# A change to a kernel

A Trainium2 kernel in Tile for eight cores. Each change is traced through the code before it is run; then its result is given, and at the end why.

## The inputs

From the reference program:

~~~python
kernel_name = 'mk_perceiver_d1_seqx_r2_d1a2cd'
~~~

The reference program's inputs, by name, type and shape, before any split over the cores:

~~~text
x: bfloat16 [8, 128, 512]
ctx_1024: bfloat16 [8, 2048, 512]
L0_xattn_Wq: bfloat16 [512, 512]
L0_xattn_Wk: bfloat16 [512, 512]
L0_xattn_Wv: bfloat16 [512, 512]
L0_xattn_Wo: bfloat16 [512, 512]
L0_attn_key: bfloat16 [1024, 2, 512]
L0_attn_value: bfloat16 [1024, 2, 512]
L0_attn_in_w: bfloat16 [1536, 512]
L0_attn_in_b: bfloat16 [1536]
L0_attn_out_w: bfloat16 [512, 512]
L0_attn_out_b: bfloat16 [512]
L0_ffn_router_w: bfloat16 [8, 512]
L0_ffn_w1: bfloat16 [8, 512, 2048]
L0_ffn_w2: bfloat16 [8, 2048, 512]
~~~

## The kernel

This version passes the check below.

~~~python
from concourse import mybir
import concourse.bass as bass
from concourse.masks import make_identity
from concourse.kernels.custom_comms.mesh import (
    tile_mesh_allgather_device,
    tile_mesh_einops_device,
)
G8 = [list(range(8))]
BF = mybir.dt.bfloat16
F32 = mybir.dt.float32
F16 = mybir.dt.float16
I32 = mybir.dt.int32
U32 = mybir.dt.uint32
AF = mybir.ActivationFunctionType
OP = mybir.AluOpType
AX = mybir.AxisListType
CORES = ("core_a", "core_b", "hbm")
RND = 1536.0
EPS = 1e-5
CAP = 321
ISQ = 1.0 / (32.0 ** 0.5)
SLOTS = [(0, 128), (128, 128), (256, 65)]
def input_shard_spec():
    return {
        "x": (CORES, None, None),
        "ctx_1024": (CORES, None, None),
        "L0_ffn_w1": (CORES, None, None),
        "L0_ffn_w2": (CORES, None, None),
    }
PIECES = [(0, 256), (256, 256)]
def layer_norm(nc, sb, x, out, cst, tag, parts=1):
    w = 512 // parts
    st = sb.tile([128, parts, 6], F32, name="ln_st_" + tag)
    mv = sb.tile([128, 2], F32, name="ln_mv_" + tag)
    lv = sb.tile([128, 1], F32, name="ln_lv_" + tag)
    rs = sb.tile([128, 1], F32, name="ln_rs_" + tag)
    for i in range(parts):
        nc.vector.bn_stats(st[:, i, :], x[:, i * w : (i + 1) * w])
    nc.vector.bn_aggr(mv[:], st[:])
    nc.scalar.activation(lv[:], mv[:, 1:2], AF.Ln, bias=cst["eps"][:])
    nc.scalar.activation(rs[:], lv[:], AF.Exp, scale=-0.5)
    nc.vector.tensor_scalar(out=out, in0=x, scalar1=mv[:, 0:1], scalar2=rs[:], op0=OP.subtract, op1=OP.mult)
def all_max(tc, sb, ps, m, cols, cst, tag, warm=None):
    nc = tc.nc
    n, k = m.shape[1], len(cols)
    ag = sb.tile([128, 8, n], F32, name="gm_ag_" + tag)
    tile_mesh_allgather_device(tc, ag[:], m[:], "R p f -> S p R f", replica_groups=G8)
    mr = sb.tile([128, k], F32, name="gm_mr_" + tag)
    dg = sb.tile([128, k, 128], F32, name="gm_dg_" + tag)
    pb = ps.tile([128, k, 128], F32, name="gm_pb_" + tag, tag="tiny", bufs=1)
    for i, (a, b) in enumerate(cols):
        nc.vector.tensor_reduce(out=mr[:, i : i + 1], in_=ag[:, :, a:b], op=OP.max, axis=AX.XY)
    for i in range(k):
        nc.vector.tensor_scalar(out=dg[:, i, :], in0=cst["identf"][:], scalar1=mr[:, i : i + 1], scalar2=None, op0=OP.mult)
        nc.tensor.matmul(pb[:, i, :], lhsT=cst["ones128"][:], rhs=dg[:, i, :], start=True, stop=True)
    return pb
def keep_warm(nc, ps_tile, cst, n):
    for _ in range(n):
        nc.tensor.matmul(ps_tile, lhsT=cst["warm"][:, 0:128], rhs=cst["warm"][:, 0:128], start=True, stop=True, skip_group_check=True)
def constants(nc, cp):
    c = {}
    nc.scalar.preload_act_table_set("natural_log_exp_and_others")
    c["eps"] = cp.tile([128, 1], F32, name="eps")
    nc.vector.memset(c["eps"][:], EPS)
    c["rnd"] = cp.tile([128, 1], F32, name="rnd")
    nc.vector.memset(c["rnd"][:], RND)
    c["warm"] = cp.tile([128, 512], BF, name="warm")
    nc.vector.memset(c["warm"][:], 0.0)
    c["identf"] = cp.tile([128, 128], F32, name="identf")
    make_identity(nc, c["identf"][:])
    c["ident"] = cp.tile([128, 128], BF, name="ident")
    nc.vector.tensor_copy(c["ident"][:], c["identf"][:])
    c["ones128"] = cp.tile([128, 128], F32, name="ones128")
    nc.gpsimd.memset(c["ones128"][:], 1.0)
    c["ones1"] = cp.tile([1, 128], BF, name="ones1")
    nc.vector.memset(c["ones1"][:], 1.0)
    c["ones32"] = cp.tile([128, 32], BF, name="ones32")
    nc.vector.memset(c["ones32"][:], 1.0)
    c["one8"] = cp.tile([128, 8], F32, name="one8")
    nc.vector.memset(c["one8"][:], 1.0)
    mi = cp.tile([128, 128], I32, name="mask_i")
    nc.gpsimd.iota(mi[:], pattern=[[-1, 128]], base=128, channel_multiplier=1)
    nc.vector.tensor_single_scalar(out=mi[:], in_=mi[:], scalar=3, op=OP.bitwise_and)
    mf = cp.tile([128, 128], F32, name="mask_f")
    nc.vector.tensor_copy(mf[:], mi[:])
    c["mk"] = cp.tile([128, 128], BF, name="mk")
    c["mq"] = cp.tile([128, 128], BF, name="mq")
    nc.vector.memset(c["mk"][:], 0.0)
    nc.vector.memset(c["mq"][:], 0.0)
    nc.vector.tensor_scalar(out=c["mk"][0:4, :], in0=mf[0:4, :], scalar1=0.0, scalar2=None, op0=OP.is_equal)
    nc.vector.tensor_scalar(out=c["mq"][0:4, :], in0=mf[0:4, :], scalar1=0.0, scalar2=1e30, op0=OP.is_equal, op1=OP.mult)
    nc.vector.memset(c["mk"][32:33, :], 1.0)
    nc.vector.memset(c["mq"][32:33, :], -1e30)
    kr = cp.tile([128, 128], F32, name="keyrow")
    nc.gpsimd.iota(kr[:], pattern=[[4, 4], [16, 8], [1, 4]], base=0, channel_multiplier=0, allow_small_or_imprecise_dtypes=True)
    kd = cp.tile([128, 128], F32, name="keydiag")
    nc.vector.tensor_mul(kd[:], kr[:], c["identf"][:])
    kc = cp.tile([128, 1], F32, name="keycol")
    nc.vector.reduce_sum(kc[:], kd[:], axis=AX.X)
    c["before"] = cp.tile([128, 128], BF, name="before")
    nc.vector.tensor_scalar(out=c["before"][:], in0=kr[:], scalar1=kc[:], scalar2=None, op0=OP.is_gt)
    c["slot"] = cp.tile([128, CAP], BF, name="slotiota")
    nc.gpsimd.iota(c["slot"][:], pattern=[[1, CAP]], base=-160, channel_multiplier=0, allow_small_or_imprecise_dtypes=True)
    c["iota8"] = cp.tile([128, 8], F32, name="iota8")
    nc.gpsimd.iota(c["iota8"][:], pattern=[[1, 8]], base=0, channel_multiplier=0, allow_small_or_imprecise_dtypes=True)
    return c
def load_inputs(tc, ins, kp, sb, pid):
    nc = tc.nc
    t = {}
    def plain(name, shape, src, pool, eng=nc.sync):
        t[name] = pool.tile(shape, BF, name=name)
        eng.dma_start(out=t[name][:], in_=src)
    def trans(name, src, rows, parts, pool):
        t[name] = pool.tile([128, 4, rows], BF, name=name)
        n = rows // parts
        for i in range(parts):
            nc.sync.dma_start_transpose(out=t[name][:, :, i * n : (i + 1) * n], in_=src[i * n : (i + 1) * n, :])
    ctx = ins["ctx_1024"][0]
    plain("x", [128, 512], ins["x"][0], kp, nc.scalar)
    trans("ctxT0", ctx[0:256, :], 256, 1, sb)
    trans("WkT", ins["L0_xattn_Wk"][:, :], 512, 1, sb)
    trans("ctxT1", ctx[256:512, :], 256, 1, sb)
    trans("WvT", ins["L0_xattn_Wv"][:, :], 512, 1, sb)
    trans("WqT", ins["L0_xattn_Wq"][:, :], 512, 1, sb)
    for c in range(1, 4):
        trans("ctxT%d" % (2 * c), ctx[512 * c : 512 * c + 256, :], 256, 1, sb)
        trans("ctxT%d" % (2 * c + 1), ctx[512 * c + 256 : 512 * c + 512, :], 256, 1, sb)
    trans("WoT", ins["L0_xattn_Wo"][:, :], 512, 1, sb)
    plain("rw", [8, 512], ins["L0_ffn_router_w"][:, :], kp)
    plain("ib", [1, 1536], ins["L0_attn_in_b"][:].unsqueeze(0), kp)
    plain("ob", [1, 512], ins["L0_attn_out_b"][:].unsqueeze(0), kp)
    t["wn"] = sb.tile([128, 2, 512], BF, name="wn")
    in_w, out_w = ins["L0_attn_in_w"], ins["L0_attn_out_w"]
    nc.scalar.dma_start(out=t["wn"][:, 0, :], in_=in_w[bass.ds(pid * 128, 128), :])
    nc.scalar.dma_start(out=t["wn"][0:64, 1, :], in_=in_w[bass.ds(pid * 64 + 1024, 64), :])
    nc.scalar.dma_start(out=t["wn"][64:128, 1, :], in_=out_w[bass.ds(pid * 64, 64), :])
    plain("w1", [128, 4, 2048], ins["L0_ffn_w1"][0].rearrange("(k p) f -> p k f", p=128), kp)
    plain("w2", [128, 16, 512], ins["L0_ffn_w2"][0].rearrange("(k p) f -> p k f", p=128), kp)
    return t
def cross_attention(tc, t, kp, sb, ps, cst, x1):
    nc = tc.nc
    W = Weights(tc, t, kp, sb, ps, cst)
    PE = mybir.EngineType.PE
    KT = [sb.tile([128, 4, 256], BF, name="KT%d" % c) for c in range(8)]
    V = [sb.tile([128, 512], BF, name="V%d" % i) for i in range(16)]
    QT = sb.tile([128, 4, 128], BF, name="QT")
    O = ps.tile([128, 4, 128], F32, name="O")
    den = ps.tile([128, 512], F32, name="den")
    PT, A = {}, {}
    rwT = kp.tile([128, 4, 8], BF, name="rwT")
    xn = sb.tile([128, 512], BF, name="xn")
    layer_norm(nc, sb, t["x"][:], xn[:], cst, "a")
    def k_group(c, gs):
        p = ps.tile([128, 512], F32, name="pk", tag="pj", bufs=2)
        for i, g in enumerate(gs):
            for e in range(4):
                nc.tensor.matmul(p[:, i * 256 : (i + 1) * 256], lhsT=t["WkT"][:, e, g * 128 : (g + 1) * 128], rhs=t["ctxT%d" % c][:, e, :], start=(e == 0), stop=(e == 3))
        nc.vector.tensor_copy(KT[c][:, gs[0] : gs[-1] + 1, :], p[:].rearrange("p (g k) -> p g k", g=len(gs)))
    def v_group(i):
        p = ps.tile([128, 512], F32, name="pv", tag="pj", bufs=2)
        o = (i % 2) * 128
        for e in range(4):
            nc.tensor.matmul(p[:], lhsT=t["ctxT%d" % (i // 2)][:, e, o : o + 128], rhs=t["WvT"][:, e, :], start=(e == 0), stop=(e == 3))
        nc.vector.tensor_copy(V[i][:], p[:])
    def scores(i):
        S = ps.tile([128, 4, 512], F32, name="S")
        o = (i % 2) * 128
        for g in range(4):
            for j in range(4):
                r = slice(32 * j, 32 * j + 32)
                nc.tensor.matmul(S[:, j, g * 128 : (g + 1) * 128], lhsT=KT[i // 2][r, g, o : o + 128], rhs=QT[r, g, :], start=True, stop=True)
        P = sb.tile([128, 4, 512], BF, name="P", bufs=6)
        nc.scalar.activation(P[:], S[:], AF.Exp, scale=ISQ)
        PT[i] = P
        if i % 2 and i < 14:
            A[i // 2] = sb.tile([128, 4, 512], BF, name="A", bufs=3)
            nc.vector.tensor_tensor(out=A[i // 2][:], in0=PT[i - 1][:], in1=P[:], op=OP.add)
    def row_sum(src, first, last):
        for j in range(4):
            nc.tensor.matmul(den[32 * j : 32 * j + 32, :], lhsT=cst["ones32"][:], rhs=src[:, j, :], start=first, stop=last, skip_group_check=True)
    def av(i):
        P = PT[i]
        for g in range(4):
            for j in range(4):
                h = g * 4 + j
                nc.tensor.matmul(O[32 * j : 32 * j + 32, g, :], lhsT=V[i][:, 32 * h : 32 * h + 32], rhs=P[:, j, g * 128 : (g + 1) * 128],
                                 start=(i == 0 and g == 0), stop=(i == 15), skip_group_check=True)
        if i >= 14:
            row_sum(P, False, i == 15)
        elif i % 2:
            row_sum(A[i // 2], i == 1, False)
    with tc.manual_schedule(engines={PE}):
        wp = ps.tile([128, 512], F32, name="wp", tag="pj", bufs=2)
        for i in range(10):
            nc.tensor.matmul(wp[:], lhsT=cst["warm"][:, 0:128], rhs=cst["warm"][:], start=True, stop=True)
        k_group(0, (0, 1))
        k_group(0, (2, 3))
        pt = ps.tile([128, 4, 128], BF, name="pt_a", tag="pj", bufs=2)
        for e in range(4):
            nc.tensor.transpose(pt[:, e, :], xn[:, e * 128 : (e + 1) * 128], cst["ident"][:])
        xnT = sb.tile([128, 4, 128], BF, name="xnT")
        nc.vector.tensor_copy(xnT[:], pt[:])
        k_group(1, (0, 1))
        k_group(1, (2, 3))
        v_group(0)
        v_group(1)
        pq = ps.tile([128, 4, 128], F32, name="pq", tag="pj", bufs=2)
        for g in range(4):
            for e in range(4):
                nc.tensor.matmul(pq[:, g, :], lhsT=t["WqT"][:, e, g * 128 : (g + 1) * 128], rhs=xnT[:, e, :], start=(e == 0), stop=(e == 3))
        nc.vector.tensor_copy(QT[:], pq[:])
        v_group(2)
        work = [("k", c, gs) for c in range(2, 8) for gs in ((0, 1), (2, 3))]
        order = work[:2]
        for n, k in enumerate(work[2:] + [None] * 3):
            order += [("v", n + 3, None)] + ([k] if k else [])
        done, adone, vdone = 0, 0, 3
        for i in range(16):
            scores(i)
            want = (i + 1) * len(order) // 15 if i < 15 else len(order)
            while adone < min(i, vdone - (1 if i < 14 else 0)):
                av(adone)
                adone += 1
            while done < want:
                kind, n, gs = order[done]
                if kind == "k":
                    k_group(n, gs)
                else:
                    v_group(n)
                    vdone += 1
                done += 1
            if i == 8:
                W.max_exchange()
                prw = ps.tile([128, 4, 8], BF, name="prw", tag="pj", bufs=2)
                for e in range(4):
                    nc.tensor.transpose(prw[:, e, :], t["rw"][:, e * 128 : (e + 1) * 128], cst["ident"][0:8, 0:8])
                nc.vector.tensor_copy(rwT[:], prw[:])
            if i == 10:
                W.quantise()
                W.finish()
        while adone < 16:
            av(adone)
            adone += 1
        wp = ps.tile([128, 512], F32, name="wp", tag="pj", bufs=2)
        keep_warm(nc, wp[:, 0:128], cst, 30)
    lden = sb.tile([128, 512], F32, name="lden")
    rden = sb.tile([128, 512], F32, name="rden")
    nc.scalar.activation(lden[:], den[:], AF.Ln)
    nc.scalar.activation(rden[:], lden[:], AF.Exp, scale=-1.0)
    OT = sb.tile([128, 4, 128], BF, name="OT")
    nc.vector.tensor_tensor(out=OT[:], in0=O[:], in1=rden[:].rearrange("p (g q) -> p g q", g=4), op=OP.mult)
    po = ps.tile([128, 512], F32, name="po", tag="pj", bufs=2)
    for g in range(4):
        nc.tensor.matmul(po[:], lhsT=OT[:, g, :], rhs=t["WoT"][:, g, :], start=(g == 0), stop=(g == 3))
    nc.vector.tensor_tensor(out=x1[:], in0=po[:], in1=t["x"][:], op=OP.add)
    return rwT, W
class Weights:
    def __init__(self, tc, t, kp, sb, ps, cst):
        self.tc, self.t, self.kp, self.sb, self.ps, self.cst = tc, t, kp, sb, ps, cst
        nc = tc.nc
        self.ws = kp.tile([128, 2], F32, name="ws")
        self.wi = kp.tile([128, 2], F32, name="wi")
        self.ws8 = kp.tile([128, 1], F32, name="ws8")
        self.wq = kp.tile([128, 8, 4, 256], BF, name="wq")
        self.brow = kp.tile([1, 1536], BF, name="brow")
    def max_exchange(self):
        nc, sb, t = self.tc.nc, self.sb, self.t
        wm = sb.tile([128, 2], F32, name="wm")
        for a in range(2):
            nc.vector.tensor_reduce(out=wm[:, a : a + 1], in_=t["wn"][:, a, :], op=OP.max, axis=AX.X, apply_absolute_value=True)
        ag = sb.tile([128, 8, 2], F32, name="wm_ag")
        last = ["WkT", "WqT", "WvT", "WoT"] + ["ctxT%d" % c for c in range(8)]
        for k, name in enumerate(last):
            nc.gpsimd.tensor_copy(ag[:, k // 2, k % 2 : k % 2 + 1], t[name][:, 3, -1:])
        tile_mesh_allgather_device(self.tc, ag[:], wm[:], "R p f -> S p R f", replica_groups=G8)
        mr = sb.tile([128, 2], F32, name="wm_mr")
        nc.vector.tensor_reduce(out=mr[:], in_=ag[:].rearrange("p r f -> p f r"), op=OP.max, axis=AX.X)
        dg = sb.tile([128, 2, 128], F32, name="wm_dg")
        for a in range(2):
            nc.vector.tensor_scalar(out=dg[:, a, :], in0=self.cst["identf"][:], scalar1=mr[:, a : a + 1], scalar2=None, op0=OP.mult)
        pb = self.ps.tile([128, 256], F32, name="wm_pb", tag="pj", bufs=2)
        nc.tensor.matmul(pb[:], lhsT=self.cst["ones128"][:], rhs=dg[:].rearrange("p a q -> p (a q)"), start=True, stop=True)
        mx = sb.tile([128, 2], F32, name="wm_mx")
        nc.vector.tensor_reduce(out=mx[:, 0:1], in_=pb[:, 0:192], op=OP.max, axis=AX.X)
        nc.vector.tensor_reduce(out=mx[:, 1:2], in_=pb[:, 192:256], op=OP.max, axis=AX.X)
        nc.vector.tensor_scalar(out=self.ws[:], in0=mx[:], scalar1=1.0 / 127.0, scalar2=1e-8, op0=OP.mult, op1=OP.max)
        nc.vector.reciprocal(self.wi[:], self.ws[:])
        nc.vector.tensor_scalar(out=self.ws8[:], in0=self.ws[:, 0:1], scalar1=1e8, scalar2=None, op0=OP.mult)
    def quantise(self):
        nc, sb, t = self.tc.nc, self.sb, self.t
        pt = self.ps.tile([128, 4, 2, 128], BF, name="wq_pt", tag="pj", bufs=2)
        for a in range(2):
            for e in range(4):
                nc.tensor.transpose(pt[:, e, a, :], t["wn"][:, a, e * 128 : (e + 1) * 128], self.cst["ident"][:])
        h = sb.tile([128, 4, 256], F16, name="wq_h")
        pv = pt[:].rearrange("p e a i -> p e (a i)")
        for a, b, k in ((0, 192, 0), (192, 256, 1)):
            nc.vector.tensor_scalar(out=h[:, :, a:b], in0=pv[:, :, a:b], scalar1=self.wi[:, k : k + 1], scalar2=RND, op0=OP.mult, op1=OP.add)
        self.mine = sb.tile([128, 1024], BF, name="wq_mine")
        nc.vector.tensor_scalar(out=self.mine[:], in0=h[:].rearrange("p e i -> p (e i)"), scalar1=RND + 127.0, scalar2=RND, op0=OP.min, op1=OP.subtract)
        nc.gpsimd.tensor_scalar(out=self.brow[:], in0=t["ib"][:], scalar1=self.wi[0:1, 0:1], scalar2=None, op0=OP.mult)
    def finish(self):
        tile_mesh_allgather_device(self.tc, self.wq[:].rearrange("p r e i -> p r (e i)"), self.mine[:], "R p f -> S p R f", replica_groups=G8)
    def block(self, w, e, g):
        return self.wq[:, 4 * w + g, e, 0:128]
    def whole(self, w, e):
        return self.wq[:, :, e, 64 * w : 64 * w + 64]
def self_attention(tc, t, W, sb, ps, cst, y1, x2):
    nc = tc.nc
    ws, ws8, brow = W.ws, W.ws8, W.brow
    def tiny(name, dt=F32, n=1):
        return sb.tile([128, n], dt, name=name)
    wt = ps.tile([128, 4, 512], F32, name="wt", tag="SH")
    warm = lambda n: keep_warm(nc, wt[:, 0, 0:128], cst, n)
    m1 = tiny("m1", n=3)
    PX = [ps.tile([128, 512], F32, name="px%d" % w, tag="px%d" % w) for w in range(3)]
    warm(8)
    nc.tensor.matmul(PX[2][:], lhsT=cst["ones1"][:], rhs=brow[:, 1024:1536], start=True, stop=False)
    for w in range(2):
        for g in range(4):
            f0 = w * 512 + g * 128
            nc.tensor.matmul(PX[w][:, g * 128 : (g + 1) * 128], lhsT=brow[:, f0 : f0 + 128], rhs=cst["ones1"][:], start=(g == 0), stop=False, skip_group_check=True)
    warm(36)
    xn = sb.tile([128, 512], BF, name="xn2")
    layer_norm(nc, sb, y1[:], xn[:], cst, "b")
    pt = ps.tile([128, 4, 128], BF, name="pt_b", tag="tiny")
    for e in range(4):
        nc.tensor.transpose(pt[:, e, :], xn[:, e * 128 : (e + 1) * 128], cst["ident"][:])
    warm(6)
    xnT = sb.tile([128, 4, 128], BF, name="xnT2")
    nc.vector.tensor_copy(xnT[:], pt[:])
    for e in range(4):
        nc.tensor.matmul(PX[2][:], lhsT=xnT[:, e, :], rhs=W.whole(2, e), start=False, stop=(e == 3))
    nc.vector.tensor_reduce(out=m1[:, 2:3], in_=PX[2][:], op=OP.max, axis=AX.X, apply_absolute_value=True)
    for w in range(2):
        for g in range(4):
            for e in range(4):
                nc.tensor.matmul(PX[w][:, g * 128 : (g + 1) * 128], lhsT=W.block(w, e, g), rhs=xnT[:, e, :], start=False, stop=(e == 3), skip_group_check=True)
        nc.vector.tensor_reduce(out=m1[:, w : w + 1], in_=PX[w][:], op=OP.max, axis=AX.X, apply_absolute_value=True)
    warm(20)
    c1 = all_max(tc, sb, ps, m1, [(0, 3), (0, 1)], cst, "1")
    warm(36)
    g1, g1q = tiny("g1"), tiny("g1q")
    nc.vector.tensor_reduce(out=g1[:], in_=c1[:, 0, :], op=OP.max, axis=AX.X)
    rg = tiny("rg")
    nc.vector.reciprocal(rg[:], g1[:])
    sxa = tiny("sxa")
    nc.vector.tensor_scalar(out=sxa[:], in0=g1[:], scalar1=ws[:, 0:1], scalar2=1.0 / 127.0, op0=OP.mult, op1=OP.mult)
    r = tiny("r")
    nc.vector.tensor_scalar(out=r[:], in0=rg[:], scalar1=127.0, scalar2=ws8[:], op0=OP.mult, op1=OP.min)
    X16 = sb.tile([128, 3, 512], F16, name="X16")
    XI = sb.tile([128, 3, 512], BF, name="XI")
    nc.scalar.activation(X16[:, 0, :], PX[0][:], AF.Identity, bias=cst["rnd"][:], scale=r[:])
    nc.scalar.activation(X16[:, 1, :], PX[1][:], AF.Identity, bias=cst["rnd"][:], scale=r[:])
    nc.vector.tensor_reduce(out=g1q[:], in_=c1[:, 1, :], op=OP.max, axis=AX.X)
    sx = tiny("sx")
    nc.vector.tensor_scalar(out=sx[:], in0=sxa[:], scalar1=1e-8, scalar2=None, op0=OP.max)
    mq = tiny("mq", F16)
    nc.vector.tensor_scalar(out=mq[:], in0=g1q[:], scalar1=r[:], scalar2=RND, op0=OP.mult, op1=OP.add)
    sxq = tiny("sxq")
    nc.vector.tensor_scalar(out=sxq[:], in0=sx[:], scalar1=ISQ * 1e8, scalar2=None, op0=OP.mult)
    mqi = tiny("mqi")
    nc.vector.tensor_scalar(out=mqi[:], in0=mq[:], scalar1=-RND, scalar2=None, op0=OP.add)
    sx8 = tiny("sx8")
    nc.vector.tensor_scalar(out=sx8[:], in0=sx[:], scalar1=1e8, scalar2=None, op0=OP.mult)
    rq = tiny("rq")
    nc.vector.reciprocal(rq[:], mqi[:])
    sqa = tiny("sqa")
    nc.vector.tensor_scalar(out=sqa[:], in0=mqi[:], scalar1=sx[:], scalar2=ISQ / 127.0, op0=OP.mult, op1=OP.mult)
    rat = tiny("rat")
    nc.vector.tensor_scalar(out=rat[:], in0=rq[:], scalar1=127.0, scalar2=sxq[:], op0=OP.mult, op1=OP.min)
    nc.vector.tensor_scalar(out=XI[:, 0, :], in0=X16[:, 0, :], scalar1=RND + 127.0, scalar2=RND, op0=OP.min, op1=OP.subtract)
    sq = tiny("sq")
    nc.vector.tensor_scalar(out=sq[:], in0=sqa[:], scalar1=1e-8, scalar2=None, op0=OP.max)
    q16 = sb.tile([128, 512], F16, name="q16")
    nc.vector.tensor_scalar(out=q16[:], in0=XI[:, 0, :], scalar1=rat[:], scalar2=RND, op0=OP.mult, op1=OP.add)
    nc.vector.tensor_scalar(out=XI[:, 1, :], in0=X16[:, 1, :], scalar1=RND + 127.0, scalar2=RND, op0=OP.min, op1=OP.subtract)
    QI = sb.tile([128, 512], BF, name="QI")
    nc.vector.tensor_scalar(out=QI[:], in0=q16[:], scalar1=RND + 127.0, scalar2=RND, op0=OP.min, op1=OP.subtract)
    nc.scalar.activation(X16[:, 2, :], PX[2][:], AF.Identity, bias=cst["rnd"][:], scale=r[:])
    ssc = tiny("ssc")
    nc.vector.tensor_scalar(out=ssc[:], in0=sq[:], scalar1=sx[:], scalar2=None, op0=OP.mult)
    nc.vector.tensor_scalar(out=XI[:, 2, :], in0=X16[:, 2, :], scalar1=RND + 127.0, scalar2=RND, op0=OP.min, op1=OP.subtract)
    S = ps.tile([128, 4, 512], F32, name="S2", tag="SH")
    for j in range(4):
        nc.tensor.matmul(S[:, j, 0:128], lhsT=cst["mk"][:], rhs=cst["mq"][:], start=True, stop=False, skip_group_check=True)
    for g in range(4):
        for j in range(4):
            rr = slice(32 * j, 32 * j + 32)
            for c in range(4):
                q = slice(g * 128 + 32 * c, g * 128 + 32 * c + 32)
                nc.tensor.matmul(S[32 * c : 32 * c + 32, j, 32 * g : 32 * g + 32], lhsT=QI[rr, q], rhs=XI[rr, 1, q], start=False, stop=True,
                                 tile_position=(32 * j, 32 * c), skip_group_check=True)
    SM = sb.tile([128, 16, 32], F32, name="SM")
    mxr = tiny("mxr", n=16)
    E = sb.tile([128, 16, 32], BF, name="E")
    sm = tiny("sm", n=16)
    rsm = tiny("rsm", n=16)
    Pn = sb.tile([128, 16, 32], BF, name="Pn")
    PTq = sb.tile([128, 512], BF, name="PTq")
    for hf in range(2):
        hs = slice(8 * hf, 8 * hf + 8)
        Sv = S[:, 2 * hf : 2 * hf + 2, 0:128].rearrange("p j (g k) -> p j g k", g=4)
        nc.vector.tensor_reduce(out=mxr[:, hs].rearrange("p (j g) -> p j g", j=2), in_=Sv, op=OP.max, axis=AX.X)
        nc.vector.tensor_tensor(out=SM[:, hs, :].rearrange("p (j g) k -> p j g k", j=2), in0=Sv,
                                in1=mxr[:, hs].rearrange("p (j g) -> p j g", j=2).unsqueeze(3).to_broadcast([128, 2, 4, 32]), op=OP.subtract)
        nc.scalar.activation(E[:, hs, :], SM[:, hs, :], AF.Exp, scale=ssc[:])
    keep_warm(nc, PX[0][:, 0:128], cst, 50)
    hh = [slice(0, 8), slice(8, 16)]
    def norm(hf, eng):
        eng.tensor_tensor(out=Pn[:, hh[hf], :], in0=E[:, hh[hf], :], in1=rsm[:, hh[hf]].unsqueeze(2).to_broadcast([128, 8, 32]), op=OP.mult)
    for hf in range(2):
        nc.vector.reduce_sum(sm[:, hh[hf]], E[:, hh[hf], :], axis=AX.X)
        nc.vector.reciprocal(rsm[:, hh[hf]], sm[:, hh[hf]])
    norm(0, nc.gpsimd)
    norm(1, nc.vector)
    for hf in range(2):
        nc.vector.transpose(PTq[:, 256 * hf : 256 * hf + 256], Pn[:, hh[hf], :].rearrange("p h k -> p (h k)"))
    H = ps.tile([128, 4, 512], F32, name="H2", tag="SH")
    for j in range(4):
        for g in range(4):
            for c in range(4):
                rr = slice(32 * c, 32 * c + 32)
                h = g * 4 + j
                o = (j * 4 + g) * 32
                nc.tensor.matmul(H[32 * j : 32 * j + 32, c, 32 * g : 32 * g + 32], lhsT=XI[rr, 2, 32 * h : 32 * h + 32], rhs=PTq[rr, o : o + 32], start=True, stop=True,
                                 tile_position=(32 * c, 32 * j), skip_group_check=True)
    Hv = H[:, :, 0:128]
    m2 = tiny("m2")
    nc.vector.tensor_reduce(out=m2[:], in_=Hv, op=OP.max, axis=AX.XY, apply_absolute_value=True)
    keep_warm(nc, PX[0][:, 0:128], cst, 18)
    c2 = all_max(tc, sb, ps, m2, [(0, 1)], cst, "2")
    keep_warm(nc, PX[0][:, 0:128], cst, 24)
    g2 = tiny("g2")
    nc.vector.tensor_reduce(out=g2[:], in_=c2[:, 0, :], op=OP.max, axis=AX.X)
    rg2 = tiny("rg2")
    nc.vector.reciprocal(rg2[:], g2[:])
    rh = tiny("rh")
    nc.vector.tensor_scalar(out=rh[:], in0=rg2[:], scalar1=127.0, scalar2=sx8[:], op0=OP.mult, op1=OP.min)
    h16 = sb.tile([128, 4, 128], F16, name="h16")
    h16v, Hq = h16[:].rearrange("p g (c q) -> p c g q", c=4), Hv.rearrange("p c (g q) -> p c g q", g=4)
    nc.scalar.activation(h16v[:, 2:4], Hq[:, 2:4], AF.Identity, bias=cst["rnd"][:], scale=rh[:])
    nc.vector.tensor_scalar(out=h16v[:, 0:2], in0=Hq[:, 0:2], scalar1=rh[:], scalar2=RND, op0=OP.mult, op1=OP.add)
    HI = sb.tile([128, 4, 128], BF, name="HI")
    nc.vector.tensor_scalar(out=HI[:], in0=h16[:], scalar1=RND + 127.0, scalar2=RND, op0=OP.min, op1=OP.subtract)
    sh = tiny("sh")
    nc.vector.tensor_scalar(out=sh[:], in0=g2[:], scalar1=sx[:], scalar2=1.0 / 127.0, op0=OP.mult, op1=OP.mult)
    so = tiny("so")
    nc.vector.tensor_scalar(out=so[:], in0=sh[:], scalar1=1e-8, scalar2=ws[:, 1:2], op0=OP.max, op1=OP.mult)
    rso = tiny("rso")
    nc.vector.reciprocal(rso[:], so[:])
    orow = sb.tile([1, 512], BF, name="orow")
    nc.vector.tensor_scalar(out=orow[:], in0=t["ob"][:], scalar1=rso[0:1, :], scalar2=None, op0=OP.mult)
    so8 = tiny("so8")
    nc.vector.tensor_scalar(out=so8[:], in0=so[:], scalar1=1e8, scalar2=None, op0=OP.mult)
    py = [ps.tile([128, 256], F32, name="py%d" % i, tag=("px0", "px2")[i]) for i in range(2)]
    m3 = tiny("m3", n=2)
    for i in range(2):
        cs = slice(4 * i, 4 * i + 4)
        for g in range(4):
            nc.tensor.matmul(py[i][:], lhsT=HI[:, g, :], rhs=W.whole(3, g)[:, cs, :], start=(g == 0), stop=False)
        nc.tensor.matmul(py[i][:], lhsT=cst["ones1"][:], rhs=orow[:, 256 * i : 256 * i + 256], start=False, stop=True)
        nc.vector.tensor_reduce(out=m3[:, i : i + 1], in_=py[i][:], op=OP.max, axis=AX.X, apply_absolute_value=True)
    keep_warm(nc, PX[1][:, 0:128], cst, 18)
    c3 = all_max(tc, sb, ps, m3, [(0, 2)], cst, "3")
    keep_warm(nc, PX[1][:, 0:128], cst, 50)
    g3 = tiny("g3")
    nc.vector.tensor_reduce(out=g3[:], in_=c3[:, 0, :], op=OP.max, axis=AX.X)
    rg3 = tiny("rg3")
    nc.vector.reciprocal(rg3[:], g3[:])
    ry = tiny("ry")
    nc.vector.tensor_scalar(out=ry[:], in0=rg3[:], scalar1=127.0, scalar2=so8[:], op0=OP.mult, op1=OP.min)
    sya = tiny("sya")
    nc.vector.tensor_scalar(out=sya[:], in0=g3[:], scalar1=so[:], scalar2=1.0 / 127.0, op0=OP.mult, op1=OP.mult)
    y16 = sb.tile([128, 512], F16, name="y16")
    YI = sb.tile([128, 512], BF, name="YI")
    a, b = slice(0, 256), slice(256, 512)
    nc.scalar.activation(y16[:, b], py[1][:], AF.Identity, bias=cst["rnd"][:], scale=ry[:])
    nc.vector.tensor_scalar(out=y16[:, a], in0=py[0][:], scalar1=ry[:], scalar2=RND, op0=OP.mult, op1=OP.add)
    sy = tiny("sy")
    nc.vector.tensor_scalar(out=sy[:], in0=sya[:], scalar1=1e-8, scalar2=None, op0=OP.max)
    for h in (a, b):
        nc.vector.tensor_scalar(out=YI[:, h], in0=y16[:, h], scalar1=RND + 127.0, scalar2=RND, op0=OP.min, op1=OP.subtract)
    for h in (a, b):
        nc.vector.scalar_tensor_tensor(out=x2[:, h], in0=YI[:, h], scalar=sy[:], in1=y1[:, h], op0=OP.mult, op1=OP.add)
def route(tc, sb, ps, cst, xf, rwT):
    nc = tc.nc
    pt = ps.tile([128, 4, 128], BF, name="pt_c", tag="m", bufs=4)
    for e in range(4):
        nc.tensor.transpose(pt[:, e, :], xf[:, e * 128 : (e + 1) * 128], cst["ident"][:])
    xfT = sb.tile([128, 4, 128], BF, name="xfT")
    nc.vector.tensor_copy(xfT[:], pt[:])
    pl = ps.tile([128, 8], F32, name="pl", tag="tiny", bufs=1)
    for e in range(4):
        nc.tensor.matmul(pl[:], lhsT=xfT[:, e, :], rhs=rwT[:, e, :], start=(e == 0), stop=(e == 3))
    top = sb.tile([128, 8], F32, name="top")
    nc.vector.max(top[:], pl[:])
    tix = sb.tile([128, 8], U32, name="tix")
    nc.vector.max_index(tix[:], top[:], pl[:])
    tif = sb.tile([128, 2], F32, name="tif")
    nc.vector.tensor_copy(tif[:], tix[:, 0:2])
    o0 = sb.tile([128, 8], F32, name="o0")
    nc.vector.tensor_scalar(out=o0[:], in0=cst["iota8"][:], scalar1=tif[:, 0:1], scalar2=None, op0=OP.is_equal)
    M = sb.tile([128, 8, 1], BF, name="M")
    nc.vector.scalar_tensor_tensor(out=M[:, :, 0], in0=cst["iota8"][:], scalar=tif[:, 1:2], in1=o0[:], op0=OP.is_equal, op1=OP.add)
    return M, (top, tif, o0)
def gates(nc, sb, cst, top, tif, o0):
    nl1 = sb.tile([128, 1], F32, name="nl1")
    nc.vector.tensor_scalar(out=nl1[:], in0=top[:, 0:1], scalar1=-1.0, scalar2=None, op0=OP.mult)
    e2 = sb.tile([128, 1], F32, name="e2")
    nc.scalar.activation(e2[:], top[:, 1:2], AF.Exp, bias=nl1[:])
    sw = sb.tile([128, 1], F32, name="sw")
    nc.scalar.activation(sw[:], e2[:], AF.Silu)
    o1 = sb.tile([128, 8], F32, name="o1")
    nc.vector.tensor_scalar(out=o1[:], in0=cst["iota8"][:], scalar1=tif[:, 1:2], scalar2=None, op0=OP.is_equal)
    dn = sb.tile([128, 1], F32, name="dn")
    nc.vector.tensor_scalar(out=dn[:], in0=e2[:], scalar1=1.0, scalar2=None, op0=OP.add)
    g0 = sb.tile([128, 1], F32, name="g0")
    nc.vector.reciprocal(g0[:], dn[:])
    o2 = sb.tile([128, 8], F32, name="o2")
    nc.vector.scalar_tensor_tensor(out=o2[:], in0=o1[:], scalar=e2[:], in1=o0[:], op0=OP.mult, op1=OP.add)
    G = sb.tile([128, 8], F32, name="G")
    nc.vector.tensor_scalar(out=G[:], in0=o2[:], scalar1=g0[:], scalar2=None, op0=OP.mult)
    return G
def experts(tc, t, sb, ps, cst, rwT, x2, outs):
    nc = tc.nc
    xf = sb.tile([128, 512], BF, name="xf")
    layer_norm(nc, sb, x2[:], xf[:], cst, "c", parts=2)
    XA = [sb.tile([128, 8, 256], BF, name="XA%d" % h) for h in range(2)]
    tile_mesh_allgather_device(tc, XA[0][:], xf[:, 0:256], "R p f -> S p R f", replica_groups=G8)
    M, chosen = route(tc, sb, ps, cst, xf, rwT)
    wt = ps.tile([128, 128], F32, name="wt3", tag="dt", bufs=2)
    keep_warm(nc, wt[:], cst, 30)
    MR = sb.tile([128, 8, 1], BF, name="MR")
    tile_mesh_einops_device(tc, MR[:], M[:], rearrange="R p S f -> S p R f", replica_groups=G8)
    tile_mesh_allgather_device(tc, XA[1][:], xf[:, 256:512], "R p f -> S p R f", replica_groups=G8)
    res = sb.tile([128, 512], F32, name="res")
    nc.gpsimd.tensor_tensor(out=res[:], in0=x2[:], in1=xf[:], op=OP.add)
    G = gates(nc, sb, cst, *chosen)
    pr = ps.tile([128, 1], F32, name="pr", tag="tiny", bufs=1)
    for r in range(8):
        nc.tensor.matmul(pr[:], lhsT=cst["before"][:], rhs=MR[:, r, :], start=(r == 0), stop=(r == 7))
    incl = sb.tile([128, 8], F32, name="incl")
    nc.vector.tensor_tensor_scan(incl[:], cst["one8"][:], MR[:, :, 0], 0.0, op0=OP.mult, op1=OP.add)
    off = sb.tile([128, 8], F32, name="off")
    nc.vector.tensor_scalar(out=off[:], in0=MR[:, :, 0], scalar1=-4097.0, scalar2=4096.0 - 160.0, op0=OP.mult, op1=OP.add)
    offi = sb.tile([128, 8], F32, name="offi")
    nc.vector.tensor_tensor(out=offi[:], in0=off[:], in1=incl[:], op=OP.add)
    sl = sb.tile([128, 8], F32, name="sl")
    nc.vector.tensor_scalar(out=sl[:], in0=offi[:], scalar1=pr[:], scalar2=None, op0=OP.add)
    D = [sb.tile([128, CAP], BF, name="D%d" % r) for r in range(8)]
    for r in range(8):
        nc.vector.tensor_scalar(out=D[r][:], in0=cst["slot"][:], scalar1=sl[:, r : r + 1], scalar2=None, op0=OP.is_equal)
    SO = sb.tile([128, 8], F32, name="SO")
    tile_mesh_einops_device(tc, SO[:].unsqueeze(2), sl[:].unsqueeze(2), rearrange="R p S f -> S p R f", replica_groups=G8)
    bufT = [sb.tile([128, CAP], BF, name="bufT%d" % e) for e in range(4)]
    pd = [ps.tile([128, CAP], F32, name="pd%d" % e, tag="m", bufs=4) for e in range(4)]
    for h in range(2):
        for r in range(8):
            for e in range(2):
                nc.tensor.matmul(pd[2 * h + e][:], lhsT=XA[h][:, r, e * 128 : (e + 1) * 128], rhs=D[r][:], start=(r == 0), stop=(r == 7))
    for e in range(4):
        (nc.vector.tensor_copy if e % 2 else nc.scalar.copy)(bufT[e][:], pd[e][:])
    hT = [sb.tile([128, CAP], BF, name="hT%d" % f) for f in range(16)]
    Dg = [sb.tile([128, CAP], BF, name="Dg%d" % r) for r in range(8)]
    for r in range(8):
        nc.vector.tensor_scalar(out=Dg[r][:], in0=cst["slot"][:], scalar1=SO[:, r : r + 1], scalar2=G[:, r : r + 1], op0=OP.is_equal, op1=OP.mult)
    for f in range(16):
        ph = ps.tile([128, CAP], F32, name="ph", tag="m", bufs=4)
        for e in range(4):
            nc.tensor.matmul(ph[:], lhsT=t["w1"][:, e, f * 128 : (f + 1) * 128], rhs=bufT[e][:], start=(e == 0), stop=(e == 3))
        nc.scalar.activation(hT[f][:], ph[:], AF.Silu)
    DT = sb.tile([128, 3, 1024], BF, name="DT")
    for s, (o, n) in enumerate(SLOTS):
        pdt = ps.tile([128, 1024], BF, name="pdt", tag="dt", bufs=2)
        for r in range(8):
            nc.tensor.transpose(pdt[0:n, r * 128 : (r + 1) * 128], Dg[r][:, o : o + n], cst["ident"][:])
        nc.vector.tensor_copy(DT[0:n, s, :], pdt[0:n, :])
    ov = outs[0].rearrange("l (c b r) d -> c l b r d", c=4, b=4)
    def combine(i, oa, ob, a, w):
        pc = ps.tile([128, w], F32, name="pc", tag="dt", bufs=2)
        for s, (o, n) in enumerate(SLOTS):
            for r in range(8):
                rhs = oa[:, r, s, :] if s < 2 else ob[:, r, :]
                nc.tensor.matmul(pc[:], lhsT=DT[0:n, s, r * 128 : (r + 1) * 128], rhs=rhs, start=(s == 0 and r == 0), stop=(s == 2 and r == 7))
        fin = sb.tile([128, w], BF, name="fin%d" % i)
        nc.vector.tensor_tensor(out=fin[:], in0=pc[:], in1=res[:, a : a + w], op=OP.add)
        FA = sb.tile([128, 8, w], BF, name="FA%d" % i)
        tile_mesh_allgather_device(tc, FA[:], fin[:], "R p f -> S p R f", replica_groups=G8)
        for c in range(4):
            eng = (nc.sync, nc.scalar)[c % 2]
            eng.dma_start(out=ov[c][:, :, :, a : a + w].rearrange("l b r d -> l (b r) d"), in_=FA[32 * c : 32 * c + 32, :, :])
    pend = []
    for i, (a, w) in enumerate(PIECES):
        og = sb.tile([128, 2, w], BF, name="og%d" % i)
        oh = sb.tile([65, w], BF, name="oh%d" % i)
        oa = sb.tile([128, 8, 2, w], BF, name="oa%d" % i)
        ob = sb.tile([65, 8, w], BF, name="ob%d" % i)
        for s, (o, n) in enumerate(SLOTS):
            p2 = ps.tile([128, w], F32, name="p2", tag="m", bufs=4)
            for f in range(16):
                nc.tensor.matmul(p2[0:n, :], lhsT=hT[f][:, o : o + n], rhs=t["w2"][:, f, a : a + w], start=(f == 0), stop=(f == 15))
            nc.vector.tensor_copy(og[:, s, :] if s < 2 else oh[:], p2[0:n, :])
            if s == 1:
                tile_mesh_allgather_device(tc, oa[:].rearrange("p r s f -> p r (s f)"), og[:].rearrange("p s f -> p (s f)"), "R p f -> S p R f", replica_groups=G8)
        tile_mesh_allgather_device(tc, ob[:], oh[:], "R p f -> S p R f", replica_groups=G8)
        pend.append((i, oa, ob, a, w))
    for args in pend:
        combine(*args)
def kernel(tc, ins, outs):
    nc = tc.nc
    pid = nc.scalar.partition_id()
    with tc.sbuf_pool(name="const", bufs=1) as cp, tc.sbuf_pool(name="keep", bufs=1) as kp:
        cst = constants(nc, cp)
        x1 = kp.tile([128, 512], BF, name="x1")
        with tc.sbuf_pool(name="s1", bufs=1) as sb:
            t = load_inputs(tc, ins, kp, sb, pid)
            with tc.psum_pool(name="ps1", bufs=1) as ps:
                rwT, W = cross_attention(tc, t, kp, sb, ps, cst, x1)
        with tc.sbuf_pool(name="s2", bufs=1, reuse_waits="tile") as sb:
            y1 = sb.tile([128, 512], BF, name="y1")
            tile_mesh_einops_device(tc, y1[:], x1[:], rearrange="R (c b S) f -> S (c R b) f", sizes={"c": 4, "b": 4}, replica_groups=G8)
            x2 = sb.tile([128, 512], F32, name="x2")
            with tc.psum_pool(name="ps2", bufs=1, reuse_waits="tile") as ps:
                with tc.manual_schedule(engines={mybir.EngineType.PE, mybir.EngineType.DVE, mybir.EngineType.Activation, mybir.EngineType.Pool}):
                    self_attention(tc, t, W, sb, ps, cst, y1, x2)
            with tc.psum_pool(name="ps3", bufs=1, reuse_waits="tile") as ps:
                experts(tc, t, sb, ps, cst, rwT, x2, outs)
~~~

## The check

Each version is built for the chip and then run in the instruction-level simulator with its race detector on. The run must end, and the outputs must be finite and agree with the reference within bounds. A version can fail by a data race, a semaphore race, a deadlock, NaN or inf, wrong values, a read of memory that it has not written, or a refusal by the build. The simulator fills memory that was never written with NaN and refuses most reads of bytes that still belong to an earlier tile. Tile gives a tile its slot at its first write; tiles of one tag take their slots in the order in which the code first writes them, while other ready work may be reordered; a deadlock over slots is found when the kernel is built.

## Change 1, to the kernel above

~~~diff
--- before.py
+++ after.py
@@ -117,8 +117,9 @@
             nc.sync.dma_start_transpose(out=t[name][:, :, i * n : (i + 1) * n], in_=src[i * n : (i + 1) * n, :])
     ctx = ins["ctx_1024"][0]
     plain("x", [128, 512], ins["x"][0], kp, nc.scalar)
+    trans("WkT0", ins["L0_xattn_Wk"][0:256, :], 256, 1, sb)
     trans("ctxT0", ctx[0:256, :], 256, 1, sb)
-    trans("WkT", ins["L0_xattn_Wk"][:, :], 512, 1, sb)
+    trans("WkT1", ins["L0_xattn_Wk"][256:512, :], 256, 1, sb)
     trans("ctxT1", ctx[256:512, :], 256, 1, sb)
     trans("WvT", ins["L0_xattn_Wv"][:, :], 512, 1, sb)
     trans("WqT", ins["L0_xattn_Wq"][:, :], 512, 1, sb)
@@ -131,9 +132,9 @@
     plain("ob", [1, 512], ins["L0_attn_out_b"][:].unsqueeze(0), kp)
     t["wn"] = sb.tile([128, 2, 512], BF, name="wn")
     in_w, out_w = ins["L0_attn_in_w"], ins["L0_attn_out_w"]
-    nc.scalar.dma_start(out=t["wn"][:, 0, :], in_=in_w[bass.ds(pid * 128, 128), :])
-    nc.scalar.dma_start(out=t["wn"][0:64, 1, :], in_=in_w[bass.ds(pid * 64 + 1024, 64), :])
-    nc.scalar.dma_start(out=t["wn"][64:128, 1, :], in_=out_w[bass.ds(pid * 64, 64), :])
+    nc.sync.dma_start(out=t["wn"][:, 0, :], in_=in_w[bass.ds(pid * 128, 128), :])
+    nc.sync.dma_start(out=t["wn"][0:64, 1, :], in_=in_w[bass.ds(pid * 64 + 1024, 64), :])
+    nc.sync.dma_start(out=t["wn"][64:128, 1, :], in_=out_w[bass.ds(pid * 64, 64), :])
     plain("w1", [128, 4, 2048], ins["L0_ffn_w1"][0].rearrange("(k p) f -> p k f", p=128), kp)
     plain("w2", [128, 16, 512], ins["L0_ffn_w2"][0].rearrange("(k p) f -> p k f", p=128), kp)
     return t
@@ -154,8 +155,8 @@
         p = ps.tile([128, 512], F32, name="pk", tag="pj", bufs=2)
         for i, g in enumerate(gs):
             for e in range(4):
-                nc.tensor.matmul(p[:, i * 256 : (i + 1) * 256], lhsT=t["WkT"][:, e, g * 128 : (g + 1) * 128], rhs=t["ctxT%d" % c][:, e, :], start=(e == 0), stop=(e == 3))
-        nc.vector.tensor_copy(KT[c][:, gs[0] : gs[-1] + 1, :], p[:].rearrange("p (g k) -> p g k", g=len(gs)))
+                nc.tensor.matmul(p[:, i * 256 : (i + 1) * 256], lhsT=t["WkT%d" % (g // 2)][:, e, g % 2 * 128 : g % 2 * 128 + 128], rhs=t["ctxT%d" % c][:, e, :], start=(e == 0), stop=(e == 3))
+        nc.vector.tensor_copy(KT[c][:, gs[0] : gs[-1] + 1, :], p[:, 0 : 256 * len(gs)].rearrange("p (g k) -> p g k", g=len(gs)))
     def v_group(i):
         p = ps.tile([128, 512], F32, name="pv", tag="pj", bufs=2)
         o = (i % 2) * 128
@@ -172,9 +173,9 @@
         P = sb.tile([128, 4, 512], BF, name="P", bufs=6)
         nc.scalar.activation(P[:], S[:], AF.Exp, scale=ISQ)
         PT[i] = P
-        if i % 2 and i < 14:
+        if i % 2 and i < 12:
             A[i // 2] = sb.tile([128, 4, 512], BF, name="A", bufs=3)
-            nc.vector.tensor_tensor(out=A[i // 2][:], in0=PT[i - 1][:], in1=P[:], op=OP.add)
+            nc.gpsimd.tensor_tensor(out=A[i // 2][:], in0=PT[i - 1][:], in1=P[:], op=OP.add)
     def row_sum(src, first, last):
         for j in range(4):
             nc.tensor.matmul(den[32 * j : 32 * j + 32, :], lhsT=cst["ones32"][:], rhs=src[:, j, :], start=first, stop=last, skip_group_check=True)
@@ -185,10 +186,11 @@
                 h = g * 4 + j
                 nc.tensor.matmul(O[32 * j : 32 * j + 32, g, :], lhsT=V[i][:, 32 * h : 32 * h + 32], rhs=P[:, j, g * 128 : (g + 1) * 128],
                                  start=(i == 0 and g == 0), stop=(i == 15), skip_group_check=True)
-        if i >= 14:
+        if i >= 12:
             row_sum(P, False, i == 15)
-        elif i % 2:
-            row_sum(A[i // 2], i == 1, False)
+        if i % 2 and 5 <= i:
+            p = (i - 5) // 2
+            row_sum(A[p], p == 0, False)
     with tc.manual_schedule(engines={PE}):
         wp = ps.tile([128, 512], F32, name="wp", tag="pj", bufs=2)
         for i in range(10):
@@ -203,31 +205,34 @@
         k_group(1, (0, 1))
         k_group(1, (2, 3))
         v_group(0)
-        v_group(1)
         pq = ps.tile([128, 4, 128], F32, name="pq", tag="pj", bufs=2)
         for g in range(4):
             for e in range(4):
                 nc.tensor.matmul(pq[:, g, :], lhsT=t["WqT"][:, e, g * 128 : (g + 1) * 128], rhs=xnT[:, e, :], start=(e == 0), stop=(e == 3))
         nc.vector.tensor_copy(QT[:], pq[:])
+        v_group(1)
         v_group(2)
-        work = [("k", c, gs) for c in range(2, 8) for gs in ((0, 1), (2, 3))]
-        order = work[:2]
-        for n, k in enumerate(work[2:] + [None] * 3):
-            order += [("v", n + 3, None)] + ([k] if k else [])
-        done, adone, vdone = 0, 0, 3
+        v_group(3)
+        work = [("k", c, (g,)) for c in range(2, 8) for g in range(4)]
+        order = work[:4]
+        for n in range(12):
+            order += [("v", n + 4, None)] + work[2 * n + 4 : 2 * n + 6]
+        cost = {"k": 1, "v": 2}
+        total = sum(cost[k[0]] for k in order[:-2])
+        done, adone, vdone, spent = 0, 0, 4, 0
         for i in range(16):
             scores(i)
-            want = (i + 1) * len(order) // 15 if i < 15 else len(order)
             while adone < min(i, vdone - (1 if i < 14 else 0)):
                 av(adone)
                 adone += 1
-            while done < want:
+            while done < len(order) and (i == 15 or (done < len(order) - 2 and spent < (i + 1) * total / 15)):
                 kind, n, gs = order[done]
                 if kind == "k":
                     k_group(n, gs)
                 else:
                     v_group(n)
                     vdone += 1
+                spent += cost[kind]
                 done += 1
             if i == 8:
                 W.max_exchange()
@@ -269,7 +274,7 @@
         for a in range(2):
             nc.vector.tensor_reduce(out=wm[:, a : a + 1], in_=t["wn"][:, a, :], op=OP.max, axis=AX.X, apply_absolute_value=True)
         ag = sb.tile([128, 8, 2], F32, name="wm_ag")
-        last = ["WkT", "WqT", "WvT", "WoT"] + ["ctxT%d" % c for c in range(8)]
+        last = ["WkT0", "WkT1", "WqT", "WvT", "WoT"] + ["ctxT%d" % c for c in range(8)]
         for k, name in enumerate(last):
             nc.gpsimd.tensor_copy(ag[:, k // 2, k % 2 : k % 2 + 1], t[name][:, 3, -1:])
         tile_mesh_allgather_device(self.tc, ag[:], wm[:], "R p f -> S p R f", replica_groups=G8)
@@ -437,12 +442,12 @@
     nc.vector.reciprocal(rg2[:], g2[:])
     rh = tiny("rh")
     nc.vector.tensor_scalar(out=rh[:], in0=rg2[:], scalar1=127.0, scalar2=sx8[:], op0=OP.mult, op1=OP.min)
-    h16 = sb.tile([128, 4, 128], F16, name="h16")
-    h16v, Hq = h16[:].rearrange("p g (c q) -> p c g q", c=4), Hv.rearrange("p c (g q) -> p c g q", g=4)
+    h16 = sb.tile([128, 4, 4, 32], F16, name="h16")
+    h16v, Hq = h16[:], Hv.rearrange("p c (g q) -> p c g q", g=4)
     nc.scalar.activation(h16v[:, 2:4], Hq[:, 2:4], AF.Identity, bias=cst["rnd"][:], scale=rh[:])
     nc.vector.tensor_scalar(out=h16v[:, 0:2], in0=Hq[:, 0:2], scalar1=rh[:], scalar2=RND, op0=OP.mult, op1=OP.add)
     HI = sb.tile([128, 4, 128], BF, name="HI")
-    nc.vector.tensor_scalar(out=HI[:], in0=h16[:], scalar1=RND + 127.0, scalar2=RND, op0=OP.min, op1=OP.subtract)
+    nc.vector.tensor_scalar(out=HI[:].rearrange("p g (c q) -> p g c q", c=4), in0=h16[:].rearrange("p c g q -> p g c q"), scalar1=RND + 127.0, scalar2=RND, op0=OP.min, op1=OP.subtract)
     sh = tiny("sh")
     nc.vector.tensor_scalar(out=sh[:], in0=g2[:], scalar1=sx[:], scalar2=1.0 / 127.0, op0=OP.mult, op1=OP.mult)
     so = tiny("so")
@@ -463,7 +468,7 @@
         nc.vector.tensor_reduce(out=m3[:, i : i + 1], in_=py[i][:], op=OP.max, axis=AX.X, apply_absolute_value=True)
     keep_warm(nc, PX[1][:, 0:128], cst, 18)
     c3 = all_max(tc, sb, ps, m3, [(0, 2)], cst, "3")
-    keep_warm(nc, PX[1][:, 0:128], cst, 50)
+    keep_warm(nc, PX[1][:, 0:128], cst, 60)
     g3 = tiny("g3")
     nc.vector.tensor_reduce(out=g3[:], in_=c3[:, 0, :], op=OP.max, axis=AX.X)
     rg3 = tiny("rg3")
@@ -527,19 +532,20 @@
     xf = sb.tile([128, 512], BF, name="xf")
     layer_norm(nc, sb, x2[:], xf[:], cst, "c", parts=2)
     XA = [sb.tile([128, 8, 256], BF, name="XA%d" % h) for h in range(2)]
-    tile_mesh_allgather_device(tc, XA[0][:], xf[:, 0:256], "R p f -> S p R f", replica_groups=G8)
+    tile_mesh_allgather_device(tc, XA[0][:], xf[:, 0:256], "R p f -> S p R f", replica_groups=G8, stream="b")
     M, chosen = route(tc, sb, ps, cst, xf, rwT)
     wt = ps.tile([128, 128], F32, name="wt3", tag="dt", bufs=2)
-    keep_warm(nc, wt[:], cst, 30)
+    keep_warm(nc, wt[:], cst, 32)
     MR = sb.tile([128, 8, 1], BF, name="MR")
     tile_mesh_einops_device(tc, MR[:], M[:], rearrange="R p S f -> S p R f", replica_groups=G8)
-    tile_mesh_allgather_device(tc, XA[1][:], xf[:, 256:512], "R p f -> S p R f", replica_groups=G8)
+    tile_mesh_allgather_device(tc, XA[1][:], xf[:, 256:512], "R p f -> S p R f", replica_groups=G8, stream="c")
     res = sb.tile([128, 512], F32, name="res")
     nc.gpsimd.tensor_tensor(out=res[:], in0=x2[:], in1=xf[:], op=OP.add)
     G = gates(nc, sb, cst, *chosen)
     pr = ps.tile([128, 1], F32, name="pr", tag="tiny", bufs=1)
     for r in range(8):
         nc.tensor.matmul(pr[:], lhsT=cst["before"][:], rhs=MR[:, r, :], start=(r == 0), stop=(r == 7))
+    keep_warm(nc, wt[:], cst, 12)
     incl = sb.tile([128, 8], F32, name="incl")
     nc.vector.tensor_tensor_scan(incl[:], cst["one8"][:], MR[:, :, 0], 0.0, op0=OP.mult, op1=OP.add)
     off = sb.tile([128, 8], F32, name="off")
@@ -586,7 +592,7 @@
         fin = sb.tile([128, w], BF, name="fin%d" % i)
         nc.vector.tensor_tensor(out=fin[:], in0=pc[:], in1=res[:, a : a + w], op=OP.add)
         FA = sb.tile([128, 8, w], BF, name="FA%d" % i)
-        tile_mesh_allgather_device(tc, FA[:], fin[:], "R p f -> S p R f", replica_groups=G8)
+        tile_mesh_allgather_device(tc, FA[:], fin[:], "R p f -> S p R f", replica_groups=G8, stream="bc"[i % 2])
         for c in range(4):
             eng = (nc.sync, nc.scalar)[c % 2]
             eng.dma_start(out=ov[c][:, :, :, a : a + w].rearrange("l b r d -> l (b r) d"), in_=FA[32 * c : 32 * c + 32, :, :])
@@ -603,13 +609,13 @@
             nc.vector.tensor_copy(og[:, s, :] if s < 2 else oh[:], p2[0:n, :])
             if s == 1:
                 tile_mesh_allgather_device(tc, oa[:].rearrange("p r s f -> p r (s f)"), og[:].rearrange("p s f -> p (s f)"), "R p f -> S p R f", replica_groups=G8)
-        tile_mesh_allgather_device(tc, ob[:], oh[:], "R p f -> S p R f", replica_groups=G8)
+        tile_mesh_allgather_device(tc, ob[:], oh[:], "R p f -> S p R f", replica_groups=G8, stream="b")
         pend.append((i, oa, ob, a, w))
     for args in pend:
         combine(*args)
 def kernel(tc, ins, outs):
     nc = tc.nc
-    pid = nc.scalar.partition_id()
+    pid = nc.sync.partition_id()
     with tc.sbuf_pool(name="const", bufs=1) as cp, tc.sbuf_pool(name="keep", bufs=1) as kp:
         cst = constants(nc, cp)
         x1 = kp.tile([128, 512], BF, name="x1")
~~~

### Trace

1. The hunks, in order:
 - `load_inputs`: `WkT` becomes `WkT0` and `WkT1`, each [128,4,256]. The three `wn` loads move to `nc.sync`.
 - `k_group`: takes `WkT%d % (g // 2)` and copies `p[:, 0 : 256 * len(gs)]` (tag `pj`).
 - `scores`: pair sums only for i < 12, now on GpSimd (tags `A`, 3 slots, and `P`, 6 slots).
 - `av`: row sums of P from i >= 12; A[p] is consumed at i = 2p+5 (PSUM tile `den`).
 - Schedule: `v_group(1)` moves, `v_group(3)` is added, K work is cut into single groups, and the quota goes by cost.
 - `max_exchange`: `last` has 13 names.
 - `h16`: layout becomes p c g q, and the `HI` write is rearranged.
 - `keep_warm` counts change, and a new run of 12 goes into `wt`.
 - `stream="b"` / `"c"` on some gathers; `partition_id` from sync.

2. Loads. `WkT0` takes rows 0 to 255 of Wk, `WkT1` rows 256 to 511. For g = 0..3, `g // 2` gives 0,0,1,1 and `g % 2 * 128` gives 0,128,0,128, so each 128-row head group is found under the right name. Both tiles are written before `k_group(0, (0, 1))`. The split adds no bytes: 2 x 4 x 256 x 2 equals 4 x 512 x 2. The register `pid` is now made by sync and used only by sync DMAs, so it agrees with its engine.

3. `k_group` with one group. For `gs = (2,)`, i = 0, the matmuls fill p[:, 0:256], and the copy reads exactly those 256 columns into `KT[c][:, 2:3, :]`. The other half of p is not read. The shape [128,1,256] matches. This closes, provided each group is issued before the scores that read it.

4. The order list. `work` has 6 x 4 = 24 items: indices 0-3 are c=2, 4-7 c=3, 8-11 c=4, 12-15 c=5, 16-19 c=6, 20-23 c=7. `order = work[:4]`, then for n = 0..11 a V group n+4 and `work[2 * n + 4 : 2 * n + 6]`.
 - n=0: v4, k3.0, k3.1.
 - n=7: v11, k6.2, k6.3.
 - n=8: v12, k7.0, k7.1.
 - n=9: v13, `work[22:24]` = k7.2, k7.3.
 - n=10: v14. n=11: v15.
 The length is 36. `order[:-2]` drops v14 and v15, so `total` = 24 + 10 x 2 = 44.

5. Cumulative cost: 4 after c=2; each n up to 9 adds 4. K tile 3 is complete at 12, c=4 at 20, c=5 at 28, c=6 at 36. Then v12 ends at 38, k7.0 at 39, k7.1 at 40, v13 at 42, k7.2 at 43, k7.3 at 44.

6. Does every K tile finish before its first scores? `scores(i)` stands at the top of the trip and reads `KT[i // 2]` for all four g. The work of trip i runs after it, while `spent < (i + 1) * total / 15`, that is 2.933 per trip.
 - Trip 0: limit 2.93, spent 3. Trip 1: limit 5.87, spent goes 4, then 6. c=2 is complete before `scores(4)`.
 - Trip 5: limit 17.6, so 12 was passed well before `scores(6)`.
 - Trip 7: limit 23.47, above 20 for `scores(8)`.
 - Trip 9: limit 29.33, above 28 for `scores(10)`.
 - Trip 11: limit 35.2; 35 is below it, so one more item brings spent to 36, just enough for `scores(12)`.
 - Trip 12: limit 38.13; 38 is below it, so k7.0 goes out and spent is 39.
 - Trip 13: limit 14 x 44 / 15 = 41.07. 39 gives k7.1 (40); 40 gives v13 (42); 42 is not below 41.07, so the loop stops.
 - Trip 14 begins with `scores(14)`, and 14 // 2 = 7. Its matmuls take `lhsT=KT[i // 2][r, g, o : o + 128]` for g = 2 and 3. k7.2 and k7.3 have not been issued; they come later in trip 14, where the limit is 44.

7. Could another write cover `KT[7][:, 2:4, :]`? `KT` is written only by the copy in `k_group`. Before the loop only c = 0 and 1 are called. Each KT c has its own name, so no slot is recycled from another KT. PE runs under `manual_schedule`, in program order, and the data dependence also follows the order in which the code is traced: the later copies are ordered after the read, not before it. The passing version had whole pairs and a quota of 14 x 25 // 15 = 23 by trip 13, past its last K item at position 22. The new quota falls two units short. The fault is certain: 256 columns-worth of K in each of two groups are read unwritten.

8. The av side. At trip 13, `vdone` is 13 (v12 done), so av goes to 11; at trip 14, `vdone` is 14 and av goes to 13. P(i) needs slot i-6, released by av(i-6), which stands earlier. A[3] is written after scores(7) and needs A[0], consumed by av(5) in trip 6. No slot cycle appears.

9. `den`. A[0] comes at av(5) with `first` True, before any `row_sum(P, ...)` at 12. A[1] to A[5] follow at 7 to 15. P12 to P15 complete the sum. A[5] is added after `stop=True`; the Trainium skill's PSUM page says the last flag has no observable effect, so the accumulation stands. GpSimd reads P and writes A in SBUF, which is legal.

10. Later places. 13 names give k // 2 up to 6, inside 8, and cover every transposed tile. In `h16`, both writers cover c 0:2 and 2:4, and the `HI` view places c and q as before. The `wt` warm matmuls write a tile never read. How `stream` assigns its semaphores and queues is not printed, so nothing is concluded from it.

11. Ranking. The first fault is the read of `KT[7]` groups 2 and 3 by `scores(14)`, certain on every schedule. The bytes were never written, so in the simulator they would hold NaN. The forecast is a failure met as a read of unwritten memory, with NaN as the next way of seeing the same fault.

Verdict before the run: it reads memory that it has not written, or goes out of bounds (chance of passing: 3 in 100).

### Result

The version read memory that it had not written, or went out of bounds.

~~~text
concourse.bass_interp.WorkerFailure: Worker process crashed during simulation: 1 (exit code 1), 2 (exit code 1), 3 (exit code 1), 4 (exit code 1), 5 (exit code 1), 6 (exit code 1), 7 (exit code 1), 8 (exit code 1)
Worker 1 raised RuntimeError: Attempt to read data for sbuf tensor KT7_210 (id: 58) accessed memory that's uninitialized
(The other workers' errors are in this exception's `raised`, and on stderr.)
~~~

## Trying a fix

Step 6 found this fault: the message's `KT7_210` is `KT[7]`, read by `scores(14)` before k7.2 and k7.3, because trip 13 stops at 42 of 44 units. The quota must reach 44 by trip 13; dividing by 14 supplies that and keeps the cost weighting.

~~~diff
--- before.py
+++ after.py
@@ -226,5 +226,5 @@
                 av(adone)
                 adone += 1
-            while done < len(order) and (i == 15 or (done < len(order) - 2 and spent < (i + 1) * total / 15)):
+            while done < len(order) and (i == 15 or (done < len(order) - 2 and spent < (i + 1) * total / 14)):
                 kind, n, gs = order[done]
                 if kind == "k":
~~~

Spent now reaches 4, 14, 22, 30, 38 and 44 after trips 0, 3, 6, 8, 11 and 13, so K tiles 2 to 7 precede scores 4 to 14. Row work av(9) stays before scores(15), and v14 and v15 stay in trip 15, so no slot cycle appears. The crash came early in the kernel, so a fault in the `stream` gathers or the late `den` sum could still show. A pass is likely. Chance of passing: 87 in 100.

The patched version passed the check.

The run confirms that the read of unwritten bytes is gone and that no other fault shows in the simulator; the patched version was not run on a chip. "The quota must reach 44 by trip 13" is too strict: `spent` must reach 44, which the limit gives once it exceeds 43. The patch cures the fault, and trip 14 loses its K work. The `stream` and `den` hunks passed only together with the rest, so no run tested either alone.

## Why change 1 failed

The rule is in the check: bytes must be written before they are read. PE stands under `manual_schedule` and keeps the order of the code, and a read depends only on writes traced before it. Before the change these lines were protected by the quota, 23 items by trip 13 with the last K item the 22nd. A chip would be harmed too, since the matmuls of `scores(14)` would consume whatever bytes lay there (not run).

The trace in hindsight. The forecast was right. Step 6 decided it; step 7 excluded any other writer of `KT[7]`. Recounted and agreeing: 36 items, `total` 44, limits 35.2, 38.13 and 41.07, the slots of `P` and `A`, and the old quota 14 x 25 // 15 = 23. One detail of step 7 is false: `scores(14)` has `o` = 0, so it reads 128 unwritten columns in each of groups 2 and 3, not 256; the other 128 are read by `scores(15)`, after trip 14 has issued their copies. Step 8 is incomplete: a slot of `P` is released by the GpSimd pair sum as well as by av(i-6), and that sum also stands earlier. The verdict turns on neither. Step 10 left `stream` open because its workings are not printed; the patched version passes with the `stream` arguments in place, and the run of the failing version ended at the `KT` read, so it says nothing about them.

To carry over. When a change re-paces interleaved producers, run the new pacing through every trip and check that each producer, the last one included, is issued before its first reader, since later code that writes a tile cannot feed an earlier read.
